# A change to a kernel

A Trainium2 kernel in raw Bass. Each change is traced through the code before it is run; then its result is given, and at the end why.

## The inputs

From the reference program:

~~~python
kernel_name = 'mk_gnn_resnorm_d1_gnn_r8_8547be'
_drawn_inputs = setup_inputs
def setup_inputs(seed: int=0):
    np.random.seed(seed)
    _w = jnp.asarray
    def _rec_inputs():
        import jax
        import jax.numpy as jnp
        _gk = jax.random.key(seed)
        x = -0.0001006 + 1 * jax.random.normal(jax.random.fold_in(_gk, 1), (12500, 96), jnp.float32)
        _s = jax.random.randint(jax.random.fold_in(_gk, 2), (200000,), 0, 12500, jnp.int32)
        _d = jax.random.randint(jax.random.fold_in(_gk, 3), (200000,), 0, 12500, jnp.int32)
        _loop = jnp.arange(12500, dtype=jnp.int32)
        src = jnp.concatenate([_s, _d, _loop])
        dst = jnp.concatenate([_d, _s, _loop])
        _o = jnp.argsort(dst, stable=True)
        src = src[_o]
        dst = dst[_o]
        edge_attr_96 = 5.93493e-05 + 1.00006 * jax.random.normal(jax.random.fold_in(_gk, 11), (412500, 96), jnp.float32)
        return (x, src, dst, edge_attr_96)
    x, src, dst, edge_attr_96 = _rec_inputs()
    def _L0_gnn_setup():
        import jax, jax.numpy as jnp
        import numpy as np
        N_NODES = 6250
        N_EDGES = 100000
        IN_DIM = 96
        NUM_HEADS = 8
        HEAD_DIM = IN_DIM // NUM_HEADS
        key = jax.random.key(seed)
        ks = jax.random.split(key, 11)
        s = 1.0 / np.sqrt(IN_DIM)
        return {'x': jax.random.normal(ks[0], (N_NODES, IN_DIM), dtype=jnp.float32), 'edge_index': jax.random.randint(ks[1], (2, N_EDGES), 0, N_NODES, dtype=jnp.int64), 'edge_attr': jax.random.normal(ks[2], (N_EDGES, IN_DIM), dtype=jnp.float32), 'Wq': jax.random.normal(ks[3], (IN_DIM, IN_DIM), dtype=jnp.float32) * s, 'bq': jax.random.normal(ks[4], (IN_DIM,), dtype=jnp.float32) * s, 'Wk': jax.random.normal(ks[5], (IN_DIM, IN_DIM), dtype=jnp.float32) * s, 'bk': jax.random.normal(ks[6], (IN_DIM,), dtype=jnp.float32) * s, 'We': jax.random.normal(ks[7], (IN_DIM, IN_DIM), dtype=jnp.float32) * s, 'be': jax.random.normal(ks[8], (IN_DIM,), dtype=jnp.float32) * s, 'Wv': jax.random.normal(ks[9], (IN_DIM, IN_DIM), dtype=jnp.float32) * s, 'bv': jax.random.normal(ks[10], (IN_DIM,), dtype=jnp.float32) * s}
    _L0_gnn_all = _L0_gnn_setup()
    _L0_gnn_in = {k: v for k, v in _L0_gnn_all.items() if k in ('Wq', 'bq', 'Wk', 'bk', 'We', 'be', 'Wv', 'bv')}
    del _L0_gnn_all
    return {'x': x, 'src': src, 'dst': dst, 'edge_attr_96': edge_attr_96, 'L0_gnn_Wq': _L0_gnn_in['Wq'], 'L0_gnn_bq': _L0_gnn_in['bq'], 'L0_gnn_Wk': _L0_gnn_in['Wk'], 'L0_gnn_bk': _L0_gnn_in['bk'], 'L0_gnn_We': _L0_gnn_in['We'], 'L0_gnn_be': _L0_gnn_in['be'], 'L0_gnn_Wv': _L0_gnn_in['Wv'], 'L0_gnn_bv': _L0_gnn_in['bv']}
def setup_inputs(seed=0):
    import zlib
    import numpy as np
    out = dict(_drawn_inputs(seed))
    spreads = {}
    factors = {}
    for name, (base, spread) in spreads.items():
        noise = np.random.default_rng([zlib.crc32(name.encode()), seed]).standard_normal(out[name].shape)
        drawn = base * np.exp(spread * noise) if base else spread * noise
        out[name] = jnp.asarray(drawn.astype(out[name].dtype))
    for name, factor in factors.items():
        out[name] = (out[name] * factor).astype(out[name].dtype)
    return out
~~~

## The kernel

This version passes the check below. Parts that the changes do not touch are left out, as marked.

~~~python
from contextlib import ExitStack
import concourse.bass as bass
from concourse import mybir
ALU = mybir.AluOpType
ACT = mybir.ActivationFunctionType
AX_X = mybir.AxisListType.X
F32 = mybir.dt.float32
BF16 = mybir.dt.bfloat16
I32 = mybir.dt.int32
I16 = mybir.dt.int16
P = 128
HEADS = 8
G = 4
CHUNK = P * G
WIN = 32
WIN_SHIFT = 5
PARTS = 3
SUM_LAG = 5
DEPTH = 4
MSG_RING = 8
OUT_RING = 8
TURN_DST = 9
SQ = 32
SEL = WIN * PARTS
SEL_READ = 106
SEL_LOAD = 102
RING = 8
HALF = RING // 2
EA_RING = 16
EA_GROUP = 8
EA_AHEAD = 12
IDX_RING = 16
IDX_GROUP = 4
IDX_AHEAD = 8
NP = 125
NP16 = 112
BATCH = 4
NOWHERE = -1.0e6
def at_least(engine, sem, value):
    if not (isinstance(value, int) and value <= 0):
        engine.wait_ge(sem, value)
def run_steps(engine, step, chunks, lag, round_values=None, lead=0, unroll=RING, ahead=0):
    rounds = (chunks - 1 - ahead) // unroll
    for s in range(-lead, unroll):
        step(s, s % unroll, None)
    with engine.Fori(1, rounds) as i:
        values = [None] * unroll if round_values is None else round_values(i)
        for u in range(unroll):
            step(i * unroll + u, u, values[u])
    for s in range(rounds * unroll, chunks + lag):
        step(s, s % unroll, None)
def run_batches(engine, step, batches, lag, shift=0, unroll=4):
    rounds = (batches - 1 - shift) // unroll
    for b in range(unroll + shift):
        step(b, b % unroll)
    with engine.Fori(1, rounds) as i:
        for u in range(unroll):
            step(i * unroll + u + shift, (u + shift) % unroll)
    for b in range(rounds * unroll + shift, batches + lag):
        step(b, b % unroll)
def gnn_kernel(nc, x, src, dst, edge_attr, Wq, bq, Wk, bk, We, be, Wv, bv, out):
    N, D = x.shape
    E = src.shape[0]
    HD = D // HEADS
    DA = D + 1
    DZ = D + HEADS
    C = (E + CHUNK - 1) // CHUNK
    FULL = E // CHUNK
    DUP = C * CHUNK - E
    NQ = 115
    NJ = FULL // NQ
    TILES = N // NP
    N_PAD = (N + WIN + P - 1) // P * P
    QSCALE = float(HD) ** -0.5
    EPS_LN = 1e-5
    assert NQ * NJ == FULL and FULL == C - 1 and NP * TILES == N
    BATCHES = TILES // BATCH
    assert TILES % BATCH == 0 and BATCHES % 4 == 1 and 1 << WIN_SHIFT == WIN
    assert N_PAD < 1 << 15 and SEL <= P
    assert G * D + WIN <= 512 and D % SQ == 0 and P % SQ == 0 and BATCH * max(DZ, NP) <= 512 and NQ * G <= 512 and BATCH % 2 == 0
    kv_dram = nc.dram_tensor("kv_table", (N, 2 * D), F32)
    q_dram = nc.dram_tensor("q_table", (N_PAD * PARTS, D), BF16)
    dst16_dram = nc.dram_tensor("dst_by_chunk", (C * CHUNK,), I16)
    base_dram = nc.dram_tensor("chunk_base", (C,), I32)
    extra_dram = nc.dram_tensor("chunk_extra_windows", (C,), I32)
    with ExitStack() as ctx:
        def sb(name, shape, dt=F32):
            return ctx.enter_context(nc.sbuf_tensor(name, shape, dt))
        def sem(name):
            return ctx.enter_context(nc.semaphore(name))
        iota_i = sb("iota_i", [P, P], I32)
        part_i = sb("part_i", [P, 1], I32)
        iota = sb("iota", [P, P])
        part = sb("part", [P, 1])
        sel_row_i = sb("sel_row_i", [P, 1], I32)
        sel_row = sb("sel_row", [P, 1])
        ident = sb("ident", [P, P])
        w_kvq = sb("w_kvq", [DA, 3 * D])
        w_e = sb("w_e", [DA, D])
        kv_mem = sb("kv_mem", [P, RING * G * 2 * D])
        kv = kv_mem[:, :].rearrange("p (c g d) -> p c g d", g=G, d=2 * D)
        x_in = kv_mem[:, 0:4 * BATCH * D].rearrange("p (u j d) -> p u j d", j=BATCH, d=D)
        kv_out = kv_mem[:, 4 * BATCH * D:12 * BATCH * D].rearrange("p (u j d) -> p u j d", j=BATCH, d=2 * D)
        ea_mem = sb("ea_mem", [P, EA_RING * CHUNK])
        ea = ea_mem[0:D, :].rearrange("p (c e) -> p c e", e=CHUNK)
        src_nat = ea_mem[0:NQ, 0:NJ * CHUNK]
        dst16 = ea_mem[0:NQ, NJ * CHUNK:NJ * CHUNK * 3 // 2].bitcast(I16)
        q_out = ea_mem[:, NJ * CHUNK * 3 // 2:NJ * CHUNK * 3 // 2 + 2 * BATCH * PARTS * D].bitcast(BF16).rearrange(
            "p (u j k d) -> p u j k d", j=BATCH, k=PARTS, d=D)
        msg_mem = sb("msg_mem", [P, MSG_RING * G * DZ])
        msg = msg_mem[:, :].rearrange("p (c g f) -> p c g f", g=G, f=DZ)
        q_rest = msg_mem[:, 0:2 * BATCH * D].rearrange("p (u j d) -> p u j d", j=BATCH, d=D)
        zero = sb("zero", [P, 1])
        pad_rows = sb("pad_rows", [N_PAD - N, PARTS * D], BF16)
        accT = sb("accT", [P, N_PAD])
        xT = accT[0:DA, 0:N]
        spare = sb("spare", [P, NJ * CHUNK])
        dst_nat = spare[0:NQ, 0:NJ * CHUNK]
        dst_end_row = kv_mem[0:1, 12 * BATCH * D:12 * BATCH * D + CHUNK].bitcast(I32)
        dst16_end = kv_mem[0:1, 12 * BATCH * D + CHUNK:12 * BATCH * D + CHUNK * 3 // 2].bitcast(I16)
        dst_end = sb("dst_end", [P, G], I32)
        src_end = sb("src_end", [P, G], I32)
        lohi = sb("lohi", [P, 4, NJ])
        lohi_i = sb("lohi_i", [P, 4, NJ], I32)
        lohi_end = sb("lohi_end", [1, 4])
        lohi_end_i = sb("lohi_end_i", [1, 4], I32)
        base_tab = sb("base_tab", [1, C], I32)
        extra_tab = sb("extra_tab", [1, C], I32)
        most = sb("most", [1, 1], I32)
        base_all = sb("base_all", [P, C], I32)
        minus_id = sb("minus_id", [SEL, C])
        rel = sb("rel", [P, C * G])
        src_tab = sb("src_tab", [P, C * G])
        dst_b = sb("dst_b", [SEL_LOAD, RING, CHUNK], I16)
        q_win = sb("q_win", [SEL_READ, RING, D], BF16)
        src_idx = sb("src_idx", [P, IDX_RING, G], I32)
        eaT = sb("eaT", [DA, DEPTH, CHUNK])
        away = sb("away", [SEL, 2, CHUNK], BF16)
        ohT = sb("ohT", [SEL, MSG_RING, CHUNK], BF16)
        oh = sb("oh", [P, DEPTH, G, WIN])
        kqe = sb("kqe", [P, G, D])
        raw_score = sb("raw_score", [P, G * HEADS])
        score = sb("score", [P, 2, G * HEADS])
        f_node_id = sb("f_node_id", [SEL, 1])
        f_ohT = away[:, 0, :]
        f_rel = sb("f_rel", [P, G])
        f_oh = oh[:, 0, :, :]
        x_res = spare[:, 0:4 * BATCH * D].rearrange("p (u j d) -> p u j d", j=BATCH, d=D)
        y = kv_mem[:, 0:OUT_RING * BATCH * D].rearrange("p (u j d) -> p u j d", j=BATCH, d=D)
        z_inv = sb("z_inv", [P, 2, BATCH, HEADS])
        y_stats = sb("y_stats", [P, 2, BATCH, 6])
        mean_var = sb("mean_var", [P, 2, BATCH, 2])
        eps = sb("eps", [P, 1])
        std = sb("std", [P, 2, BATCH])
        std_inv = sb("std_inv", [P, 2, BATCH])
        shift = sb("shift", [P, 2, BATCH])
        bank = [ctx.enter_context(nc.psum_tensor(f"bank{i}", [P, 512], F32)) for i in range(8)]
        e_ps = [bank[i][:, 0:G * D] for i in range(DEPTH)]
        sum_ps = [bank[i][0:DZ, G * D:G * D + WIN] for i in range(DEPTH)]
        q_ps = bank[DEPTH:2 * DEPTH]
# ... lines 161 to 201 left out
        ea_in = [sem(f"ea_in{i}") for i in range(EA_RING // EA_GROUP)]
# ... lines 203 to 209 left out
        ea_turned = sem("ea_turned")
# ... lines 211 to 219 left out
        f_ea_in = sem("f_ea_in")
# ... lines 221 to 224 left out
        f_turned = sem("f_turned")
# ... lines 226 to 260 left out
        NODE_PARTS = [(0, NP16), (NP16, NP)]
        def landed_half(engine, c, u):
            if isinstance(c, int):
                engine.wait_ge(dst_b_in[u // HALF], 16 * (c // RING + 1))
            else:
                engine.wait_ge(dst_b_in[u // HALF], (c - u) * (16 // RING) + 16)
        def landed(engine, sems, c, u, per_load):
            if isinstance(c, int):
                engine.wait_ge(sems[u], per_load * (c // RING + 1))
            else:
                engine.wait_ge(sems[u], (c - u) * (per_load // RING) + per_load)
        IN_TAB = "these tables hold a chunk's least destination and how many further windows it has"
        def load_bases(engine, first):
            return nc.values_load_multi_w_load_instructions(
                base_tab[0:1, bass.ds(first, RING)], engines=(engine.engine,), min_val=0, max_val=N - 1,
                skip_runtime_bounds_check_because=IN_TAB)[1]
        def taken(engine, sem, value=1):
            engine.wait_ge(sem, value)
            engine.sem_clear(sem)
        f_looked = sem("f_looked")
        def further_pass(engine, chunk, every=None):
            reach = engine.value_load(most[0:1, 0:1], min_val=0, max_val=N // WIN)
            with engine.If(reach > 0):
                with engine.Fori(0, C) as c:
                    if every is not None:
                        every(c)
                    extra = engine.value_load(extra_tab[0:1, bass.ds(c, 1)], min_val=0, max_val=N // WIN)
                    with engine.If(extra > 0):
                        chunk(c, extra)
                    engine.sem_inc(f_looked, 1)
        def wait_all(engine, sems):
            for u in range(4):
                engine.wait_ge(sems[u], 32 * ((BATCHES - u + 3) // 4))
        def wait_batch(engine, sems, b, u):
            ring = len(sems)
            engine.wait_ge(sems[u], 32 * (b // ring + 1) if isinstance(b, int) else (b - u) * (32 // ring) + 32)
        def within(node):
            return nc.s_assert_within(node, 0, N - 1, skip_runtime_bounds_check_because=
                                      "a chunk's windows end with the one that holds its greatest destination")
        def load_edges(engine, s, g):
            count = min(EA_GROUP, C - s) if isinstance(s, int) else EA_GROUP
            whole = count - 1 if isinstance(s, int) and s + count == C else count
            parts = [(s * CHUNK, g * EA_GROUP, whole)] + ([(E - CHUNK, g * EA_GROUP + whole, 1)] if whole < count else [])
            for edge, slot, chunks in parts:
                for k in range(0, D, SQ):
                    engine.dma_start(ea[k:k + SQ, slot:slot + chunks, :].rearrange("i c (b f) -> i (c b) f", f=SQ),
                                     edge_attr[bass.ds(edge, chunks * CHUNK), k:k + SQ].rearrange(
                                         "(b i) f -> i b f", i=SQ)).then_inc(ea_in[g], 16)
        def landed_edges(engine, c, u):
            if isinstance(c, int):
                last = c // EA_GROUP == (C - 1) // EA_GROUP
                engine.wait_ge(ea_in[u // EA_GROUP], 16 * (D // SQ) * (c // EA_RING + (2 if last else 1)))
            else:
                engine.wait_ge(ea_in[u // EA_GROUP], (c - u) * (16 * (D // SQ) // EA_RING) + 16 * (D // SQ))
        def load_destinations(engine, s, h):
            count = min(HALF, C - s) if isinstance(s, int) else HALF
            engine.dma_start(dst_b[:, h * HALF:h * HALF + count, :], dst16_dram[bass.ds(s * CHUNK, count * CHUNK)].rearrange(
                "(a c r) -> a c r", a=1, c=count).to_broadcast((SEL_LOAD, count, CHUNK))).then_inc(dst_b_in[h], 16)
        def load_x(engine, b, h):
            for lo, hi in NODE_PARTS:
                engine.dma_start(x_in[lo:hi, h, :, :], x_t[lo:hi, bass.ds(b * BATCH, BATCH), :]).then_inc(x_in_landed[h], 16)
        block = ctx.enter_context(nc.Block())
        @block.sync
        def _(sp):
            def node_batch(b, u):
                if not isinstance(b, int) or 4 <= b < BATCHES:
                    sp.wait_ge(x_turned, b - 3)
                    load_x(sp, b, u)
                if not isinstance(b, int) or b >= 3:
                    m, um = b - 3, (u - 3) % 4
                    sp.wait_ge(kv_evac, (m + 1) * 2)
                    for lo, hi in NODE_PARTS:
                        sp.dma_start(kv_t[lo:hi, bass.ds(m * BATCH, BATCH), :], kv_out[lo:hi, um, :, :]).then_inc(kv_stored[um], 16)
            for b in range(4):
                load_x(sp, b, b)
            sp.dma_start(w_e[0:D, :], We[:, :]).then_inc(w_e_in, 16)
            sp.dma_start(w_e[D:DA, :], be.rearrange("(a d) -> a d", a=1)).then_inc(w_e_in, 16)
            sp.wait_ge(pad_zeroed, 1)
            sp.dma_start(q_dram[N * PARTS:N_PAD * PARTS, :].rearrange("(n k) d -> n (k d)", k=PARTS), pad_rows[:, :]).then_inc(pad_stored, 16)
            run_batches(sp, node_batch, BATCHES, 3)
            def load_queries(u, base):
                sp.dma_start(q_win[:, u, :], q_dram[bass.ds(base * PARTS, SEL_READ), :]).then_inc(q_win_in[u], 16)
            def half_round(s, h, bases):
                sp.wait_ge(pe_step, s - HALF)
                sp.sem_inc(loads_allowed, 1)
                for k in range(min(HALF, C - s) if isinstance(s, int) else HALF):
                    base = sp.value_load(base_tab[0:1, bass.ds(s + k, 1)], min_val=0, max_val=N - 1) if bases is None else bases[k]
                    load_queries(h * HALF + k, base)
            sp.wait_ge(src_turned, NJ)
            sp.wait_ge(dst16_stored, 32)
            load_edges(sp, 0, 0)
            for h in range(2):
                load_destinations(sp, h * HALF, h)
            def store_queries(b, u):
                sp.wait_ge(q_parts_ready, b + 1)
                for lo, hi in NODE_PARTS:
                    sp.dma_start(q_t[lo:hi, bass.ds(b * BATCH, BATCH), :, :], q_out[lo:hi, u, :, :, :]).then_inc(q_stored[u], 16)
            run_batches(sp, store_queries, BATCHES, 0)
            sp.wait_ge(tabs_in, 48)
            sp.wait_ge(pad_stored, 16)
            wait_all(sp, q_stored)
            first_bases = load_bases(sp, 0)
            for u in range(RING):
                load_queries(u, first_bases[u])
            for g in range(1, EA_RING // EA_GROUP):
                load_edges(sp, g * EA_GROUP, g)
            rounds = (C - 1) // RING
            with sp.Fori(1, rounds) as i:
                bases = load_bases(sp, i * RING)
                for h in range(2):
                    half_round(i * RING + h * HALF, h, bases[h * HALF:(h + 1) * HALF])
            for s in range(rounds * RING, C, HALF):
                half_round(s, s // HALF % 2, None)
            sp.wait_ge(most_ready, 1)
            def first_edge_of(c):
                return nc.s_assert_within(c * CHUNK - (c // (C - 1)) * DUP, 0, E - CHUNK,
                                          skip_runtime_bounds_check_because="c is below C")
            def further(c, extra):
                base = sp.value_load(base_tab[0:1, bass.ds(c, 1)], min_val=0, max_val=N - 1)
                first_edge = first_edge_of(c)
                for k in range(0, D, SQ):
                    sp.dma_start(ea[k:k + SQ, 0, :].rearrange("i (b f) -> i b f", f=SQ),
                                 edge_attr[bass.ds(first_edge, CHUNK), k:k + SQ].rearrange("(b i) f -> i b f", i=SQ)).then_inc(f_ea_in, 16)
                sp.dma_start(dst_b[0:SEL, 0, :], dst16_dram[bass.ds(c * CHUNK, CHUNK)].rearrange(
                    "(a r) -> a r", a=1).to_broadcast((SEL, CHUNK))).then_inc(f_dst_in, 16)
                sp.dma_start(q_win[0:SEL, 0, :], q_dram[bass.ds(base * PARTS, SEL), :]).then_inc(f_q_win_in, 16)
                with sp.Fori(0, extra) as j:
                    taken(sp, f_load_go)
                    row = within(base + (j + 1) * WIN)
                    sp.dma_start(q_win[0:SEL, 0, :], q_dram[bass.ds(row * PARTS, SEL), :]).then_inc(f_q_win_in, 16)
                taken(sp, f_chunk_done)
            def load_res(b, u):
                for lo, hi in NODE_PARTS:
                    sp.dma_start(x_res[lo:hi, u, :, :], x_t[lo:hi, bass.ds(b * BATCH, BATCH), :]).then_inc(x_res_in[u], 16)
            sp.wait_ge(score_ready, 1)
            for b in range(4):
# ... lines 397 to 399 left out
            def output(b, u):
                if not isinstance(b, int) or 1 <= b and b + 3 < BATCHES:
                    sp.wait_ge(res_added, b)
                    load_res(b + 3, (u + 3) % 4)
                if not isinstance(b, int) or b >= 2:
                    v = (u - 2) % OUT_RING
                    sp.wait_ge(y_ready, b - 1)
                    for lo, hi in NODE_PARTS:
                        sp.dma_start(out_t[lo:hi, bass.ds((b - 2) * BATCH, BATCH), :], y[lo:hi, v, :, :]).then_inc(y_stored[v], 16)
            run_batches(sp, output, BATCHES, 2, 4, OUT_RING)
            for u in range(OUT_RING):
                sp.wait_ge(y_stored[u], 32 * ((BATCHES - u + OUT_RING - 1) // OUT_RING))
        @block.gpsimd
        def _(pool):
            nc.gpsimd.iota(iota_i[:, :], pattern=[[1, P]], base=0, channel_multiplier=0).then_inc(iota_made, 1)
            nc.gpsimd.iota(part_i[:, :], pattern=[[0, 1]], base=0, channel_multiplier=1).then_inc(iota_made, 1)
            pool.wait_ge(iota_made, 2)
            nc.gpsimd.iota(sel_row_i[:, :], pattern=[[0, 1]], base=0,
                           channel_multiplier=(512 + PARTS - 1) // PARTS).then_inc(iota_made, 1)
            pool.wait_ge(iota_made, 3)
            nc.gpsimd.memset(xT[D:DA, 0:4 * BATCH * NP], 1.0).then_inc(ones_ready, 1)
# ... lines 421 to 433 left out
            pool.wait_ge(ones_ready, 2)
            nc.gpsimd.memset(eaT[D:DA, :, :], 1.0).then_inc(ones_ready, 1)
            pool.wait_ge(ones_ready, 3)
            nc.gpsimd.memset(accT[:, N:N_PAD], 0.0).then_inc(acc_zeroed, 1)
            pool.wait_ge(acc_zeroed, 1)
            pool.wait_ge(dst_in, 32)
            nc.gpsimd.tensor_copy(dst_nat, dst_nat.bitcast(I32)).then_inc(dst_float, 1)
            pool.wait_ge(dst_float, 1)
            nc.gpsimd.tensor_copy(dst16, dst_nat).then_inc(dst16_made, 1)
            pool.wait_ge(dst16_made, 1)
            pool.wait_ge(ends_in, 32)
            nc.gpsimd.tensor_copy(dst16_end, dst_end_row).then_inc(dst16_made, 1)
            pool.wait_ge(dst16_made, 2)
            pool.dma_start(dst16_dram[0:FULL * CHUNK].rearrange("(q r) -> q r", q=NQ), dst16).then_inc(dst16_stored, 16)
            pool.dma_start(dst16_dram[FULL * CHUNK:C * CHUNK].rearrange("(a r) -> a r", a=1), dst16_end).then_inc(dst16_stored, 16)
            pool.wait_ge(src_in, 32)
            nc.gpsimd.tensor_copy(src_nat, src_nat.bitcast(I32)).then_inc(src_float, 1)
            pool.wait_ge(range_ready, 1)
            pool.dma_start(base_dram[0:FULL].rearrange("(q j) -> q j", j=NJ), lohi_i[0:NQ, 0, :]).then_inc(range_stored, 16)
            pool.dma_start(extra_dram[0:FULL].rearrange("(q j) -> q j", j=NJ), lohi_i[0:NQ, 3, :]).then_inc(range_stored, 16)
            pool.dma_start(base_dram[FULL:C].rearrange("(a r) -> a r", a=1), lohi_end_i[:, 0:1]).then_inc(range_stored, 16)
            pool.dma_start(extra_dram[FULL:C].rearrange("(a r) -> a r", a=1), lohi_end_i[:, 3:4]).then_inc(range_stored, 16)
            pool.wait_ge(range_stored, 64)
            pool.dma_start(base_tab[:, :], base_dram.rearrange("(a c) -> a c", a=1)).then_inc(tabs_in, 16)
            pool.dma_start(extra_tab[:, :], extra_dram.rearrange("(a c) -> a c", a=1)).then_inc(tabs_in, 16)
            pool.dma_start(base_all[:, :], base_dram.rearrange("(a c) -> a c", a=1).to_broadcast((P, C))).then_inc(tabs_in, 16)
            wait_all(pool, kv_stored)
            def step(s, u, _):
                slot = u % RING
                at_least(pool, msg_ready, s - RING + 1)
                if u % IDX_GROUP == 0:
                    pool.wait_ge(src_copied, s + IDX_GROUP if not isinstance(s, int) else min(s + IDX_GROUP, C))
                pool.sem_inc(slots_taken, 1)
                for g in range(G):
                    pool.indirect_dma_start(kv[:, slot, g, :], None, kv_dram[:, :],
                                            bass.IndirectOffsetOnAxis(ap=src_idx[:, u, g:g + 1], axis=0)
                                            ).then_inc(kv_in[slot], 16)
            run_steps(pool, step, C, 0, unroll=IDX_RING)
            def gather(c):
                taken(pool, f_src_in)
                for g in range(G):
                    pool.indirect_dma_start(kv[:, 0, g, :], None, kv_dram[:, :],
                                            bass.IndirectOffsetOnAxis(ap=src_idx[:, 0, g:g + 1], axis=0)
                                            ).then_inc(f_kv_in, 16)
            def further(c, extra):
                pool.sem_inc(f_looked, 1)
            pool.wait_ge(most_ready, 1)
            further_pass(pool, further, gather)
            def finish(b, u):
                if not isinstance(b, int) or b < BATCHES:
                    pool.wait_ge(y_attended, b + 1)
                    wait_batch(pool, x_res_in, b, u % 4)
                    nc.gpsimd.tensor_tensor(y[0:NP, u, :, :], y[0:NP, u, :, :], x_res[0:NP, u % 4, :, :], ALU.add).then_inc(res_added, 1)
                if not isinstance(b, int) or b >= 2:
                    w = u % 2
                    pool.wait_ge(std_inverted, b - 1)
                    nc.gpsimd.tensor_tensor(shift[0:NP, w, :], zero[0:NP, 0:1].to_broadcast((NP, BATCH)), mean_var[0:NP, w, :, 0],
                                            ALU.subtract).then_inc(mean_negated, 1)
                    pool.wait_ge(mean_negated, b - 1)
                    nc.gpsimd.tensor_tensor(shift[0:NP, w, :], shift[0:NP, w, :], std_inv[0:NP, w, :], ALU.mult).then_inc(coef_ready, 1)
            run_batches(pool, finish, BATCHES, 2, 0, OUT_RING)
        @block.tensor
        def _(pe):
# ... lines 497 to 521 left out
            def turn(j, nat, ps, turned):
                for g in range(G):
                    last = nc.tensor.transpose(ps[:, g * NQ:(g + 1) * NQ],
                                               nat[:, j * CHUNK + g * P:j * CHUNK + (g + 1) * P], ident[0:NQ, 0:NQ])
                last.then_inc(turned, 1)
# ... lines 527 to 537 left out
            def query_batch(b, u):
                at_least(pe, q_first_off, b - 3)
                for j in range(BATCH):
                    last = nc.tensor.matmul(bank[2 + u][0:NP, j * D:(j + 1) * D], xT[:, (b * BATCH + j) * NP:(b * BATCH + j + 1) * NP],
                                            w_kvq[:, 2 * D:3 * D], start=True, stop=True)
                last.then_inc(q_done, 1)
# ... lines 544 to 552 left out
            def step(s, u, _):
# ... lines 554 to 556 left out
                if projecting:
                    pe.wait_ge(ea_turned, s + 1)
                    for g in range(G):
                        if g == 1:
# ... lines 561 to 575 left out
            def further(c, extra):
                def add_queries(first):
                    taken(pe, f_ohT_built)
                    taken(pe, f_q_win_in, 16)
                    for g in range(G):
                        last = nc.tensor.matmul(q_ps[0][:, g * D:(g + 1) * D], away[:, 0, g * P:(g + 1) * P], q_win[0:SEL, 0, :],
                                                start=first and g == 0, stop=(g == G - 1), skip_group_check=True)
                    last.then_inc(f_q_added, 1)
                taken(pe, f_turned)
                for g in range(G):
                    last = nc.tensor.matmul(e_ps[0][:, g * D:(g + 1) * D], eaT[:, 0, g * P:(g + 1) * P], w_e[:, :],
                                            start=True, stop=True)
                last.then_inc(f_e_ready, 1)
                add_queries(True)
                with pe.Fori(0, extra) as j:
                    add_queries(False)
                taken(pe, f_msg_ready)
                with pe.Fori(0, extra) as j:
                    taken(pe, f_oh_built)
                    for g in range(G):
                        last = nc.tensor.matmul(sum_ps[1], msg[:, 0, g, :], oh[:, 0, g, :],
                                                start=(g == 0), stop=(g == G - 1))
                    last.then_inc(f_sums_ready, 1)
                    taken(pe, f_acc_added)
                pe.sem_inc(f_chunk_done, 1)
                pe.sem_inc(f_chunk_done_act, 1)
# ... lines 602 to 605 left out
            def turn_back(b, u):
                h = u % 2
                at_least(pe, y_attended, b - 1)
                for j in range(BATCH):
                    last = nc.tensor.transpose(bank[h][0:NP, j * DZ:(j + 1) * DZ], acc_cols[:, b * BATCH + j, :], ident[0:DZ, 0:DZ])
                last.then_inc(acc_turned, 1)
# ... lines 612 to 614 left out
        def _(act):
            for k, (w, b) in enumerate(((Wk, bk), (Wv, bv), (Wq, bq))):
                act.dma_start(w_kvq[0:D, k * D:(k + 1) * D], w[:, :]).then_inc(w_kvq_in, 16)
                act.dma_start(w_kvq[D:DA, k * D:(k + 1) * D],
                              b.rearrange("(a d) -> a d", a=1)).then_inc(w_kvq_in, 16)
            def node_batch(b, u):
                h = u % 2
                if not isinstance(b, int) or b < BATCHES:
                    act.wait_ge(x_turned, b + 1)
                    nc.scalar.copy(xT[0:D, bass.ds(b * (BATCH * NP), BATCH * NP)], bank[h][0:D, 0:BATCH * NP]).then_inc(x_copied, 1)
                if not isinstance(b, int) or b >= 1:
                    m, um = b - 1, (u - 1) % 4
                    if not isinstance(b, int) or m >= 4:
                        wait_batch(act, kv_stored, m - 4, um)
                    for k in range(2):
                        act.wait_ge(kv_done, m * 2 + k + 1)
                        nc.scalar.copy(kv_out[0:NP, um, 2 * k:2 * k + 2, :],
                                       bank[2 + 2 * (1 - h) + k][0:NP, 0:4 * D].rearrange("p (j d) -> p j d", d=2 * D)).then_inc(kv_evac, 1)
            run_batches(act, node_batch, BATCHES, 1, 1)
            def copy_sources(s, u):
                count = max(0, min(IDX_GROUP, C - s)) if isinstance(s, int) else IDX_GROUP
                if count > 0:
                    nc.scalar.copy(src_idx[:, u:u + count, :], src_tab[:, bass.ds(s * G, count * G)].rearrange(
                        "p (c g) -> p c g", g=G)).then_inc(src_copied, count)
            act.wait_ge(src_made, NJ + 1)
            for s in range(0, IDX_AHEAD, IDX_GROUP):
                copy_sources(s, s)
            def query_batch(b, u):
                if not isinstance(b, int) or b < BATCHES:
                    act.wait_ge(q_done, b + 1)
                    if not isinstance(b, int) or b >= 4:
                        wait_batch(act, q_stored, b - 4, u)
                    nc.scalar.copy(q_out[0:NP, u, :, 0, :], bank[2 + u][0:NP, 0:BATCH * D].rearrange(
                        "p (j d) -> p j d", d=D)).then_inc(q_first, 1)
# ... lines 649 to 651 left out
                if not isinstance(b, int) or b >= 1:
                    act.wait_ge(q_first_off, b)
                    nc.scalar.copy(q_out[0:NP, (u - 1) % 4, :, 1, :], q_rest[0:NP, (u - 1) % 2, :, :]).then_inc(q_second, 1)
            act.wait_ge(zero_set, 1)
            run_batches(act, query_batch, BATCHES, 1, 1)
            act.wait_ge(node_id_ready, 1)
            def step(s, u, _):
                m, t, w = s - 1, s + DEPTH, (u + DEPTH) % RING
                if not isinstance(s, int) or 0 <= m < C:
                    act.wait_ge(score_ready, m + 1)
                    nc.scalar.activation(msg[:, (u - 1) % MSG_RING, :, D:DZ],
                                         score[:, (u - 1) % 2, :].rearrange("p (g h) -> p g h", g=G), ACT.Exp).then_inc(exp_done, 1)
                if not isinstance(s, int) or t < C:
                    if w % HALF == 0:
                        landed_half(act, t, w)
                    nc.scalar.activation(away[:, u % 2, :], dst_b[0:SEL, w, :], ACT.Abs,
                                         bias=minus_id[:, bass.ds(t, 1)]).then_inc(away_done, 1)
                    act.wait_ge(away_done, t + 1)
                    nc.scalar.activation(ohT[:, w, :], away[:, u % 2, :], ACT.Relu, bias=1.0, scale=-1.0).then_inc(ohT_built, 1)
                    if w % HALF == HALF - 1 and (not isinstance(t, int) or t + HALF + 1 < C):
                        load_destinations(act, t + HALF + 1, w // HALF)
                if u % IDX_GROUP == 0 and (not isinstance(s, int) or s >= 0):
                    copy_sources(s + IDX_AHEAD, (u + IDX_AHEAD) % IDX_RING)
                if u % EA_GROUP == EA_AHEAD % EA_GROUP and (not isinstance(s, int) or 0 <= s and s + EA_AHEAD < C):
                    load_edges(act, s + EA_AHEAD, (u + EA_AHEAD) % EA_RING // EA_GROUP)
            run_steps(act, step, C, 1, lead=DEPTH, unroll=IDX_RING, ahead=EA_AHEAD + EA_GROUP)
            def further(c, extra):
                taken(act, f_score_ready)
                nc.scalar.activation(msg[:, 0, :, D:DZ], score[:, 0, :].rearrange("p (g h) -> p g h", g=G),
                                     ACT.Exp).then_inc(f_exp_done, 1)
                taken(act, f_chunk_done_act)
            def sources(c):
                nc.scalar.copy(src_idx[:, 0, :], src_tab[:, bass.ds(c * G, G)]).then_inc(f_src_in, 1)
                act.wait_ge(f_kv_in, (c + 1) * (16 * G))
            act.wait_ge(most_ready, 1)
            further_pass(act, further, sources)
            act.wait_ge(eps_set, 1)
            def output(b, u):
                if not isinstance(b, int) or 1 <= b <= BATCHES:
                    h = (u - 1) % 2
                    act.wait_ge(var_ready, b)
                    nc.scalar.activation(std[0:NP, h, :], mean_var[0:NP, h, :, 1], ACT.Sqrt, bias=eps[0:NP, 0:1]).then_inc(rooted, 1)
                if not isinstance(b, int) or b >= 2:
                    v = (u - 2) % OUT_RING
                    act.wait_ge(coef_ready, b - 1)
                    for j in range(BATCH):
                        last = nc.scalar.activation(y[0:NP, v, j, :], y[0:NP, v, j, :], ACT.Identity,
                                                    scale=std_inv[0:NP, v % 2, j:j + 1], bias=shift[0:NP, v % 2, j:j + 1])
                    last.then_inc(y_ready, 1)
            run_batches(act, output, BATCHES, 2, 0, OUT_RING)
        @block.vector
        def _(dve):
            nc.vector.memset(eps[:, :], EPS_LN).then_inc(eps_set, 1)
            nc.vector.memset(zero[:, :], 0.0).then_inc(zero_set, 1)
            dve.wait_ge(iota_made, 3)
            nc.vector.tensor_copy(iota[:, :], iota_i[:, :]).then_inc(ident_step, 1)
            nc.vector.tensor_copy(part[:, :], part_i[:, :]).then_inc(ident_step, 1)
            nc.vector.tensor_scalar(sel_row_i[:, :], sel_row_i[:, :], 9, None, ALU.logical_shift_right).then_inc(ident_step, 1)
# ... lines 710 to 715 left out
            dve.wait_ge(dst_float, 1)
            nc.vector.tensor_reduce(lohi[0:NQ, 0, :], rows, AX_X, ALU.min).then_inc(range_step, 1)
            nc.vector.tensor_reduce(lohi[0:NQ, 1, :], rows, AX_X, ALU.max).then_inc(range_step, 1)
            dve.wait_ge(ends_in, 32)
            nc.vector.tensor_reduce(lohi_end[:, 0:1], dst_end_row, AX_X, ALU.min).then_inc(range_step, 1)
            nc.vector.tensor_reduce(lohi_end[:, 1:2], dst_end_row, AX_X, ALU.max).then_inc(range_step, 1)
            dve.wait_ge(range_step, 4)
            nc.vector.tensor_copy(lohi_i[0:NQ, 0, :], lohi[0:NQ, 0, :]).then_inc(range_step, 1)
            nc.vector.tensor_tensor(lohi_i[0:NQ, 2, :], lohi[0:NQ, 1, :], lohi[0:NQ, 0, :], ALU.subtract).then_inc(range_step, 1)
            nc.vector.tensor_copy(lohi_end_i[:, 0:1], lohi_end[:, 0:1]).then_inc(range_step, 1)
            nc.vector.tensor_tensor(lohi_end_i[:, 2:3], lohi_end[:, 1:2], lohi_end[:, 0:1], ALU.subtract).then_inc(range_step, 1)
            dve.wait_ge(range_step, 8)
            nc.vector.tensor_scalar(lohi_i[0:NQ, 3, :], lohi_i[0:NQ, 2, :], WIN_SHIFT, None, ALU.logical_shift_right).then_inc(range_step, 1)
            dve.wait_ge(range_step, 9)
            nc.vector.tensor_scalar(lohi_end_i[:, 3:4], lohi_end_i[:, 2:3], WIN_SHIFT, None, ALU.logical_shift_right).then_inc(range_ready, 1)
# ... lines 731 to 742 left out
            dve.wait_ge(tabs_in, 48)
            nc.vector.tensor_reduce(most[:, :], extra_tab[:, :], AX_X, ALU.max).then_inc(most_ready, 1)
            dve.wait_ge(most_ready, 1)
            dve.wait_ge(rel_made, NJ + 1)
            nc.vector.tensor_scalar(minus_id[:, :], base_all[0:SEL, :], sel_row[0:SEL, 0:1], -1.0,
                                    ALU.add, ALU.mult).then_inc(node_id_ready, 1)
# ... lines 749 to 756 left out
            def query_batch(b, u):
                if not isinstance(b, int) or b < BATCHES:
                    dve.wait_ge(q_first, b + 1)
                    at_least(dve, q_parts_ready, b - 1)
                    nc.vector.tensor_tensor(q_rest[0:NP, u % 2, :, :], bank[2 + u][0:NP, 0:BATCH * D].rearrange("p (j d) -> p j d", d=D),
                                            q_out[0:NP, u, :, 0, :], ALU.subtract).then_inc(q_first_off, 1)
                    if u % 2 == 0:
                        nc.vector.memset(accT[:, b * BATCH * NP:(b + 1) * BATCH * NP], 0.0).then_inc(acc_zeroed, 1)
                if not isinstance(b, int) or b >= 1:
                    dve.wait_ge(q_second, b)
                    nc.vector.tensor_tensor(q_out[0:NP, (u - 1) % 4, :, 2, :], q_rest[0:NP, (u - 1) % 2, :, :],
                                            q_out[0:NP, (u - 1) % 4, :, 1, :], ALU.subtract).then_inc(q_parts_ready, 1)
            for b in range(BATCHES + 1):
                query_batch(b, b % 4)
            dve.wait_ge(acc_zeroed, 1 + BATCHES)
            def step(s, u, base):
# ... lines 773 to 801 left out
                    nc.vector.tensor_tensor(msg[:, um % MSG_RING, :, 0:D].rearrange("p g (h d) -> p g h d", d=HD),
                                            kv[:, um, :, D:2 * D].rearrange("p g (h d) -> p g h d", d=HD),
                                            msg[:, um % MSG_RING, :, D:DZ].unsqueeze(3).to_broadcast((P, G, HEADS, HD)),
                                            ALU.mult).then_inc(msg_ready, 1)
                if scores:
                    dve.wait_ge(kqe_done, a + 1)
                    nc.vector.tensor_reduce(raw_score[:, :], kqe[:, :, :].rearrange("p g (h d) -> p (g h) d", d=HD),
                                            AX_X, ALU.add).then_inc(heads_summed, 1)
                if not isinstance(s, int) or t < C:
                    w = (u + DEPTH) % EA_RING
                    if w % EA_GROUP == 0:
                        landed_edges(dve, t, w)
                    nc.vector.transpose(eaT[0:D, v, :], ea[:, w, :]).then_inc(ea_turned, 1)
                if scores:
                    dve.wait_ge(heads_summed, a + 1)
                    nc.vector.tensor_scalar(score[:, ua % 2, :], raw_score[:, :], -5.0, 5.0, ALU.max, ALU.min).then_inc(score_ready, 1)
            run_steps(dve, step, C, SUM_LAG, lambda i: [base for k in range(2) for base in load_bases(dve, i * EA_RING + k * RING - SUM_LAG)],
                      lead=DEPTH, unroll=EA_RING, ahead=DEPTH + EA_GROUP)
            def further(c, extra):
                base = dve.value_load(base_tab[0:1, bass.ds(c, 1)], min_val=0, max_val=N - 1)
                def find_queries():
                    taken(dve, f_id_set)
                    nc.vector.tensor_tensor(f_ohT, dst_b[0:SEL, 0, :], f_node_id[:, 0:1].to_broadcast((SEL, CHUNK)),
                                            ALU.is_equal).then_inc(f_ohT_built, 1)
                    taken(dve, f_q_added)
                nc.vector.tensor_scalar(f_node_id[:, :], minus_id[:, bass.ds(c, 1)], -1.0, None, ALU.mult).then_inc(f_id_set, 1)
                taken(dve, f_ea_in, 16 * (D // SQ))
                nc.vector.transpose(eaT[0:D, 0, :], ea[:, 0, :]).then_inc(f_turned, 1)
                taken(dve, f_dst_in, 16)
                find_queries()
                with dve.Fori(0, extra) as j:
                    dve.sem_inc(f_load_go, 1)
                    nc.vector.tensor_scalar(f_node_id[:, :], f_node_id[:, :], float(WIN), None, ALU.add).then_inc(f_id_set, 1)
                    find_queries()
                dve.wait_ge(f_kv_in, (c + 1) * (16 * G))
                nc.vector.tensor_tensor(kqe[:, :, :], kv[:, 0, :, 0:D],
                                        q_ps[0][:, 0:G * D].rearrange("p (g d) -> p g d", g=G), ALU.mult).then_inc(f_kq_done, 1)
                taken(dve, f_kq_done)
                taken(dve, f_e_ready)
                nc.vector.tensor_tensor(kqe[:, :, :], kqe[:, :, :],
                                        e_ps[0].rearrange("p (g d) -> p g d", g=G), ALU.mult).then_inc(f_kqe_done, 1)
                taken(dve, f_kqe_done)
                nc.vector.tensor_reduce(raw_score[:, :], kqe[:, :, :].rearrange("p g (h d) -> p (g h) d", d=HD),
                                        AX_X, ALU.add).then_inc(f_heads_summed, 1)
                taken(dve, f_heads_summed)
                nc.vector.tensor_scalar(score[:, 0, :], raw_score[:, :], -5.0, 5.0, ALU.max, ALU.min).then_inc(f_score_ready, 1)
                taken(dve, f_exp_done)
                nc.vector.tensor_tensor(msg[:, 0, :, 0:D].rearrange("p g (h d) -> p g h d", d=HD),
                                        kv[:, 0, :, D:2 * D].rearrange("p g (h d) -> p g h d", d=HD),
                                        msg[:, 0, :, D:DZ].unsqueeze(3).to_broadcast((P, G, HEADS, HD)),
                                        ALU.mult).then_inc(f_msg_ready, 1)
                nc.vector.tensor_copy(f_rel[:, :], rel[:, bass.ds(c * G, G)]).then_inc(f_rel_set, 1)
                taken(dve, f_rel_set)
                with dve.Fori(0, extra) as j:
                    nc.vector.tensor_scalar(f_rel[:, :], f_rel[:, :], float(-WIN), None, ALU.add).then_inc(f_rel_set, 1)
                    taken(dve, f_rel_set)
                    nc.vector.tensor_tensor(f_oh, iota[:, 0:WIN].unsqueeze(1).to_broadcast((P, G, WIN)),
                                            f_rel[:, :].unsqueeze(2).to_broadcast((P, G, WIN)),
                                            ALU.is_equal).then_inc(f_oh_built, 1)
                    taken(dve, f_sums_ready)
                    acc = accT[0:DZ, bass.ds(within(base + (j + 1) * WIN), WIN)]
                    nc.vector.tensor_tensor(acc, sum_ps[1], acc, ALU.add).then_inc(f_acc_added, 1)
# ... lines 864 to 903 left out
_INS = ['x', 'src', 'dst', 'edge_attr_96', 'L0_gnn_Wq', 'L0_gnn_bq', 'L0_gnn_Wk', 'L0_gnn_bk',
        'L0_gnn_We', 'L0_gnn_be', 'L0_gnn_Wv', 'L0_gnn_bv']
def kernel(**inputs):
# ... lines 907 to 912 left out
    for name in _INS:
        a = _np.ascontiguousarray(inputs[name])
        arrays[f"in_{name}_dram"] = a
        args.append(nc.dram_tensor(f"in_{name}_dram", a.shape, _mybir.dt.from_np(a.dtype), kind="ExternalInput").ap())
    args.append(nc.dram_tensor("out_0_dram", inputs["x"].shape, _mybir.dt.float32, kind="ExternalOutput").ap())
# ... lines 918 to 921 left out
~~~

## The check

Each version is built for the chip and then run in the instruction-level simulator with its race detector on. The run must end, and the outputs must be finite and agree with the reference within bounds. A version can fail by a data race, a semaphore race, a deadlock, NaN or inf, wrong values, a read of memory that it has not written, or a refusal by the build. The simulator fills memory that was never written with NaN and refuses most reads of bytes that still belong to an earlier tile.

## Change 1, to the kernel above

~~~diff
--- before.py
+++ after.py
@@ -21,14 +21,15 @@
 OUT_RING = 8
 TURN_DST = 9
 SQ = 32
+RUN = CHUNK // SQ
 SEL = WIN * PARTS
 SEL_READ = 106
 SEL_LOAD = 102
 RING = 8
 HALF = RING // 2
-EA_RING = 16
-EA_GROUP = 8
-EA_AHEAD = 12
+EA_RING = 8
+EA_GROUP = 4
+EA_AHEAD = 8
 IDX_RING = 16
 IDX_GROUP = 4
 IDX_AHEAD = 8
@@ -88,7 +89,6 @@
             return ctx.enter_context(nc.sbuf_tensor(name, shape, dt))
         def sem(name):
             return ctx.enter_context(nc.semaphore(name))
-        iota_i = sb("iota_i", [P, P], I32)
         part_i = sb("part_i", [P, 1], I32)
         iota = sb("iota", [P, P])
         part = sb("part", [P, 1])
@@ -101,11 +101,14 @@
         kv = kv_mem[:, :].rearrange("p (c g d) -> p c g d", g=G, d=2 * D)
         x_in = kv_mem[:, 0:4 * BATCH * D].rearrange("p (u j d) -> p u j d", j=BATCH, d=D)
         kv_out = kv_mem[:, 4 * BATCH * D:12 * BATCH * D].rearrange("p (u j d) -> p u j d", j=BATCH, d=2 * D)
-        ea_mem = sb("ea_mem", [P, EA_RING * CHUNK])
-        ea = ea_mem[0:D, :].rearrange("p (c e) -> p c e", e=CHUNK)
+        iota_i = kv_mem[:, 12 * BATCH * D + CHUNK * 3 // 2:12 * BATCH * D + CHUNK * 3 // 2 + P].bitcast(I32)
+        ea_mem = sb("ea_mem", [P, EA_RING * RUN * D])
+        ea = ea_mem[0:D, :].rearrange("p (c b f) -> p c b f", b=RUN, f=D)
+        ea_runs = ea_mem[0:D, :].rearrange("p (c e) -> p c e", e=RUN * D)
         src_nat = ea_mem[0:NQ, 0:NJ * CHUNK]
         dst16 = ea_mem[0:NQ, NJ * CHUNK:NJ * CHUNK * 3 // 2].bitcast(I16)
-        q_out = ea_mem[:, NJ * CHUNK * 3 // 2:NJ * CHUNK * 3 // 2 + 2 * BATCH * PARTS * D].bitcast(BF16).rearrange(
+        dst_nat = ea_mem[0:NQ, EA_RING * RUN * D - NJ * CHUNK:EA_RING * RUN * D]
+        q_out = ea_mem[:, EA_GROUP * RUN * D:EA_GROUP * RUN * D + 2 * BATCH * PARTS * D].bitcast(BF16).rearrange(
             "p (u j k d) -> p u j k d", j=BATCH, k=PARTS, d=D)
         msg_mem = sb("msg_mem", [P, MSG_RING * G * DZ])
         msg = msg_mem[:, :].rearrange("p (c g f) -> p c g f", g=G, f=DZ)
@@ -114,8 +117,6 @@
         pad_rows = sb("pad_rows", [N_PAD - N, PARTS * D], BF16)
         accT = sb("accT", [P, N_PAD])
         xT = accT[0:DA, 0:N]
-        spare = sb("spare", [P, NJ * CHUNK])
-        dst_nat = spare[0:NQ, 0:NJ * CHUNK]
         dst_end_row = kv_mem[0:1, 12 * BATCH * D:12 * BATCH * D + CHUNK].bitcast(I32)
         dst16_end = kv_mem[0:1, 12 * BATCH * D + CHUNK:12 * BATCH * D + CHUNK * 3 // 2].bitcast(I16)
         dst_end = sb("dst_end", [P, G], I32)
@@ -125,10 +126,12 @@
         lohi_end = sb("lohi_end", [1, 4])
         lohi_end_i = sb("lohi_end_i", [1, 4], I32)
         base_tab = sb("base_tab", [1, C], I32)
-        extra_tab = sb("extra_tab", [1, C], I32)
-        most = sb("most", [1, 1], I32)
-        base_all = sb("base_all", [P, C], I32)
-        minus_id = sb("minus_id", [SEL, C])
+        base_all = msg_mem[:, 2 * BATCH * D:2 * BATCH * D + C].bitcast(I32)
+        id_mem = sb("id_mem", [P, C])
+        minus_id = id_mem[0:SEL, :]
+        extra_tab = id_mem[SEL:SEL + 1, :].bitcast(I32)
+        most_mem = sb("most", [P, 1], I32)
+        most = most_mem[SEL:SEL + 1, :]
         rel = sb("rel", [P, C * G])
         src_tab = sb("src_tab", [P, C * G])
         dst_b = sb("dst_b", [SEL_LOAD, RING, CHUNK], I16)
@@ -145,7 +148,7 @@
         f_ohT = away[:, 0, :]
         f_rel = sb("f_rel", [P, G])
         f_oh = oh[:, 0, :, :]
-        x_res = spare[:, 0:4 * BATCH * D].rearrange("p (u j d) -> p u j d", j=BATCH, d=D)
+        x_res = sb("x_res", [P, 4 * BATCH * D])[:, :].rearrange("p (u j d) -> p u j d", j=BATCH, d=D)
         y = kv_mem[:, 0:OUT_RING * BATCH * D].rearrange("p (u j d) -> p u j d", j=BATCH, d=D)
         z_inv = sb("z_inv", [P, 2, BATCH, HEADS])
         y_stats = sb("y_stats", [P, 2, BATCH, 6])
@@ -297,15 +300,19 @@
         def within(node):
             return nc.s_assert_within(node, 0, N - 1, skip_runtime_bounds_check_because=
                                       "a chunk's windows end with the one that holds its greatest destination")
+        def edge_runs(edge, chunks, k):
+            return edge_attr[bass.ds(edge, chunks * CHUNK), :].rearrange("(c i b) f -> i c (b f)", i=SQ, b=RUN)[
+                :, :, k:k + (RUN - 1) * D + SQ]
         def load_edges(engine, s, g):
             count = min(EA_GROUP, C - s) if isinstance(s, int) else EA_GROUP
             whole = count - 1 if isinstance(s, int) and s + count == C else count
             parts = [(s * CHUNK, g * EA_GROUP, whole)] + ([(E - CHUNK, g * EA_GROUP + whole, 1)] if whole < count else [])
             for edge, slot, chunks in parts:
                 for k in range(0, D, SQ):
-                    engine.dma_start(ea[k:k + SQ, slot:slot + chunks, :].rearrange("i c (b f) -> i (c b) f", f=SQ),
-                                     edge_attr[bass.ds(edge, chunks * CHUNK), k:k + SQ].rearrange(
-                                         "(b i) f -> i b f", i=SQ)).then_inc(ea_in[g], 16)
+                    engine.dma_start(ea_runs[k:k + SQ, slot:slot + chunks, 0:(RUN - 1) * D + SQ],
+                                     edge_runs(edge, chunks, k)).then_inc(ea_in[g], 16)
+        def squares(slot):
+            return ea[:, slot, :, 0:SQ]
         def landed_edges(engine, c, u):
             if isinstance(c, int):
                 last = c // EA_GROUP == (C - 1) // EA_GROUP
@@ -362,8 +369,7 @@
             first_bases = load_bases(sp, 0)
             for u in range(RING):
                 load_queries(u, first_bases[u])
-            for g in range(1, EA_RING // EA_GROUP):
-                load_edges(sp, g * EA_GROUP, g)
+            load_edges(sp, EA_GROUP, 1)
             rounds = (C - 1) // RING
             with sp.Fori(1, rounds) as i:
                 bases = load_bases(sp, i * RING)
@@ -379,8 +385,7 @@
                 base = sp.value_load(base_tab[0:1, bass.ds(c, 1)], min_val=0, max_val=N - 1)
                 first_edge = first_edge_of(c)
                 for k in range(0, D, SQ):
-                    sp.dma_start(ea[k:k + SQ, 0, :].rearrange("i (b f) -> i b f", f=SQ),
-                                 edge_attr[bass.ds(first_edge, CHUNK), k:k + SQ].rearrange("(b i) f -> i b f", i=SQ)).then_inc(f_ea_in, 16)
+                    sp.dma_start(ea_runs[k:k + SQ, 0:1, 0:(RUN - 1) * D + SQ], edge_runs(first_edge, 1, k)).then_inc(f_ea_in, 16)
                 sp.dma_start(dst_b[0:SEL, 0, :], dst16_dram[bass.ds(c * CHUNK, CHUNK)].rearrange(
                     "(a r) -> a r", a=1).to_broadcast((SEL, CHUNK))).then_inc(f_dst_in, 16)
                 sp.dma_start(q_win[0:SEL, 0, :], q_dram[bass.ds(base * PARTS, SEL), :]).then_inc(f_q_win_in, 16)
@@ -673,6 +678,8 @@
                 if u % IDX_GROUP == 0 and (not isinstance(s, int) or s >= 0):
                     copy_sources(s + IDX_AHEAD, (u + IDX_AHEAD) % IDX_RING)
                 if u % EA_GROUP == EA_AHEAD % EA_GROUP and (not isinstance(s, int) or 0 <= s and s + EA_AHEAD < C):
+                    if isinstance(s, int) and s == 0:
+                        act.wait_ge(ea_turned, EA_GROUP)
                     load_edges(act, s + EA_AHEAD, (u + EA_AHEAD) % EA_RING // EA_GROUP)
             run_steps(act, step, C, 1, lead=DEPTH, unroll=IDX_RING, ahead=EA_AHEAD + EA_GROUP)
             def further(c, extra):
@@ -811,12 +818,12 @@
                     w = (u + DEPTH) % EA_RING
                     if w % EA_GROUP == 0:
                         landed_edges(dve, t, w)
-                    nc.vector.transpose(eaT[0:D, v, :], ea[:, w, :]).then_inc(ea_turned, 1)
+                    nc.vector.transpose(eaT[0:D, v, :].rearrange("d (i b) -> d b i", b=RUN), squares(w)).then_inc(ea_turned, 1)
                 if scores:
                     dve.wait_ge(heads_summed, a + 1)
                     nc.vector.tensor_scalar(score[:, ua % 2, :], raw_score[:, :], -5.0, 5.0, ALU.max, ALU.min).then_inc(score_ready, 1)
-            run_steps(dve, step, C, SUM_LAG, lambda i: [base for k in range(2) for base in load_bases(dve, i * EA_RING + k * RING - SUM_LAG)],
-                      lead=DEPTH, unroll=EA_RING, ahead=DEPTH + EA_GROUP)
+            run_steps(dve, step, C, SUM_LAG, lambda i: [base for k in range(2) for base in load_bases(dve, i * IDX_RING + k * RING - SUM_LAG)],
+                      lead=DEPTH, unroll=IDX_RING, ahead=DEPTH + EA_GROUP)
             def further(c, extra):
                 base = dve.value_load(base_tab[0:1, bass.ds(c, 1)], min_val=0, max_val=N - 1)
                 def find_queries():
@@ -826,7 +833,7 @@
                     taken(dve, f_q_added)
                 nc.vector.tensor_scalar(f_node_id[:, :], minus_id[:, bass.ds(c, 1)], -1.0, None, ALU.mult).then_inc(f_id_set, 1)
                 taken(dve, f_ea_in, 16 * (D // SQ))
-                nc.vector.transpose(eaT[0:D, 0, :], ea[:, 0, :]).then_inc(f_turned, 1)
+                nc.vector.transpose(eaT[0:D, 0, :].rearrange("d (i b) -> d b i", b=RUN), squares(0)).then_inc(f_turned, 1)
                 taken(dve, f_dst_in, 16)
                 find_queries()
                 with dve.Fori(0, extra) as j:
~~~

### Trace

1. The diff, hunk by hunk.
- Constants: `RUN` = 16; `EA_RING` 16→8, `EA_GROUP` 8→4, `EA_AHEAD` 12→8.
- `iota_i` loses its own tensor.
- `iota_i` becomes a view of `kv_mem`; `ea_mem` grows to 8·16·96 = 12288 floats; new views `ea`, `ea_runs`; `dst_nat` and `q_out` are placed in `ea_mem`.
- `spare` is removed.
- `base_all` moves into `msg_mem`; `minus_id` and `extra_tab` share `id_mem`; `extra_tab` and `most` sit on partition 96.
- `x_res` gets its own tensor.
- `edge_runs`, new `load_edges` DMA, `squares`; semaphore `ea_in`.
- SP loads group 1 by a single call.
- SP `further` uses the new DMA; `f_ea_in`.
- ACT waits `ea_turned >= 4` at s = 0.
- DVE transpose gets new patterns; the loop names `IDX_RING`.
- DVE `further` transpose likewise.

2. Sizes. E = 412500, C = 806, FULL = 805, NJ = 7, N_PAD = 12544, BATCHES = 25. Several deciding lines are left out (the `src_nat`/`dst_nat` loads, PE's `turn` calls and step, DVE lines 710–715, 731–742, 749–756 and 773–801); nothing is assumed of them.

3. Space, bytes per partition. Added: `ea_mem` 49152 − 32768 = 16384, `x_res` 6144. Removed: `spare` 14336, `iota_i` 512, `extra_tab` 3224, `base_all` 3224. Net growth 1232.
The new total: `accT` 50176, `ea_mem` 49152, `kv_mem` 24576, `msg_mem` 13312, `rel` and `src_tab` 25792, `dst_b` 8192, `eaT` 8192, `ohT` 8192, `x_res` 6144, `base_tab` and `id_mem` 6448, `away` 2048, `oh` 2048, `q_win` 1536, `kqe` 1536, `w_kvq` 1152, `iota` and `ident` 1024, `pad_rows` 576, `w_e` 384, `src_idx` 256, `score` 256, `z_inv` 256, `lohi` pair 224, `y_stats` 192, `raw_score` 128: 211792. The rest: 160 for `mean_var`, `std`, `std_inv`, `shift`; 80 for five 16-byte tensors; 28 for seven 4-byte tensors. Sum 212060.
The Trainium skill, "SBUF — State Buffer", gives about 208 KiB usable, 212992 bytes. The margin against that round figure is 932 bytes before padding, and it fits unless alignment takes most of that.

4. `ea_mem` layout in floats: `src_nat` [0, 3584), `dst16` [3584, 5376), `q_out` [6144, 8448), `dst_nat` [8704, 12288). These are disjoint. A slot is 1536 floats, so group 0 is [0, 6144) and group 1 is [6144, 12288).
Does `load_edges(sp, 0, 0)` overwrite live data? It covers `src_nat` and `dst16`, after `sp.wait_ge(src_turned, NJ)` and `sp.wait_ge(dst16_stored, 32)`. It ends at 4608 + 1472 = 6080, short of `q_out`.

5. Does the group 1 load hit live `q_out` or `dst_nat`? `wait_all(sp, q_stored)` closes `q_out`. For `dst_nat`, Pool's read precedes `dst16_stored`. DVE's min/max precede `range_ready`, hence `tabs_in` 48, which SP waits on. PE's turn of the destinations lies in left-out lines; `q_parts_ready` comes from DVE's `query_batch`, issued after `dve.wait_ge(rel_made, NJ + 1)`, and `q_stored` follows it. The printed chain shows no gap.

6. `iota_i` takes `kv_mem` [5376, 5504), just past `dst16_end` [5120, 5376) and inside 6144. Pool writes it and DVE reads it after `iota_made >= 3`. The first overwrite is the gather to slot 7, after `wait_all(pool, kv_stored)`, downstream of PE's transposes with `ident`.

7. `base_all` takes `msg_mem` [768, 1574), after `q_rest` [0, 768). It is written by a DMA counted in `tabs_in` and read by the `minus_id` instruction after `tabs_in` 48. ACT's first Exp into `msg` follows `act.wait_ge(node_id_ready, 1)`, and DVE's message write waits downstream of scores. Other readers would be in left-out lines.

8. Partition 96. `minus_id` holds partitions 0–95 and `extra_tab` partition 96, so they are disjoint. The `tensor_reduce` reads and writes from partition 96, a quadrant start, with one tensor input. `extra_tab` is written by Pool's DMA before `tabs_in` 48, and `most` by the reduce before `most_ready`. On a `value_load` from partition 96 the Trainium skill does not say; this stays a build risk.

9. Data layout. DMA k puts on partition k+i the run starting at element k of edge 16i, 1472 long; for k = 64 it ends at 1536, the row end. Position 96b+f holds feature k+f of edge 16i+b, and the largest read is 15·96+31 = 1471, all written. The DVE transpose works in 32×32 blocks (the Trainium skill, "VectorE: DVE Perf Modes"), so block b gives out[k+f, b, i]. The pattern `"d (i b) -> d b i"` stores that at column 16i+b, the natural edge order. Each DMA of a full group has 32×4 descriptors on a side.

10. `ea_in` counts, 48 per group load. Integer case: t = 0 waits `ea_in[0]` 48, t = 4 `ea_in[1]` 48, t = 8 `ea_in[0]` 96. In the loop `w = (u + DEPTH) % 8` and the wait is (t − w)·6 + 48; t = 404 has w = 4, giving 2448 = 51·48, and chunk 404 is load 51 of group 1.
ACT has rounds = (805 − 12)//16 = 49, so its loop ends at s = 783 and loads at most chunks 788–791. At s = 796, chunk 804 has count 2, whole 1, two parts, into group 804 % 8 // 4 = 1. DVE waits 48·(100 + 2) = 4896, and loads are 100 plus 2. DVE's rounds = (805 − 8)//16 = 49 leaves t = 804 in the integer tail. The counts agree.

11. Is a group reloaded while DVE still transposes it? At step s, ACT loads chunks s+8.. over chunks s..s+3, so it needs `ea_turned >= s + 4`. At s = 0 the new wait gives 4. Can it deadlock? DVE's lead steps −4..−1 transpose chunks 0–3 and need only SP's load of group 0.
For s ≥ 4 the only wait on DVE is `act.wait_ge(score_ready, m + 1)`, that is `score_ready >= s`, the score of chunk s−1. The old code loaded s+12 into a ring of 16, over chunks s−4..s+3, the same upper bound with the same wait. DVE transposes t = s′ + 4, so chunk s+3 is transposed at DVE step s−1. The index `a` is left out; if a ≤ s′, score s−1 is issued at step s−1 or later, after that transpose on DVE's queue. The Trainium skill, "PSUM — Partial Sum Buffer", calls the VectorE queue strict FIFO; that is issue order, and no printed wait on `ea_turned >= s + 4` exists.

12. The old code overwrote only at s = 4, 12, …; the new one adds s = 8, 16, … with the same relation between score and transpose, and s = 0 with its own wait. The reload does not come too late: DVE needs chunk s+8 at step s+4, after score s−1. One load per semaphore is in flight, since the next waits for the transposes that follow landing.

13. `further`: three DMAs give `f_ea_in` 48, matched by `taken(dve, f_ea_in, 16 * (D // SQ))`; the transpose reads only written positions of slot 0. `x_res` alone in its tensor drops an alias and adds no hazard.

14. Weighing. No certain fault was found. The riskiest new access is ACT's reload of group 0 at s = 0, closed by `act.wait_ge(ea_turned, EA_GROUP)`; later reloads rest on `score_ready`. Possible but unshown: a refusal over the 932-byte margin, the partition 96 `value_load` or the strided transpose output, then a race on `dst_nat` through left-out lines. The forecast is a pass.

Verdict before the run: it passes the check (chance of passing: 66 in 100).

### Result

The version passed the check. It also gave the right result on a Trainium2 chip.

## Why change 1 passed

A near version failed with a data race:

~~~text
RaceCondition: Single-core race (core 0)
WRITE(ea_mem) without proper synchronization with prior op READ(ea_mem) which is DVE instruction #103, but this WRITE is only synchronized with DVE instructions through #99. The current op is SDMA packets on HWDGE queue of Activation (qActDynamicHW) engines 0,1,2,3,4,5,6,7,8,9,10,11,12,13,14,15 (#7 on engine 0).
Prior Instruction I-4027 : DVE StreamTranspose wait:S[ea_in0]>=48 out=[dt.float32@eaT_set:[[2048, 96], [1, 16], [16, 32]]] in=[dt.float32@ea_mem_set:[[12288, 96], [96, 16], [1, 32]]]  update:S[ea_turned]++1
[cut]
~~~

From that version to this one:

~~~diff
--- before.py
+++ after.py
@@ -679,4 +679,6 @@
                     copy_sources(s + IDX_AHEAD, (u + IDX_AHEAD) % IDX_RING)
                 if u % EA_GROUP == EA_AHEAD % EA_GROUP and (not isinstance(s, int) or 0 <= s and s + EA_AHEAD < C):
+                    if isinstance(s, int) and s == 0:
+                        act.wait_ge(ea_turned, EA_GROUP)
                     load_edges(act, s + EA_AHEAD, (u + EA_AHEAD) % EA_RING // EA_GROUP)
             run_steps(act, step, C, 1, lead=DEPTH, unroll=IDX_RING, ahead=EA_AHEAD + EA_GROUP)
~~~

The ring of edge attributes shrank to `EA_RING` = 8 with `EA_AHEAD` = 8, so ACT's reload condition `u % EA_GROUP == EA_AHEAD % EA_GROUP` now holds at s = 0. That load brings chunks 8–11 into group 0, slots 0–3, which DVE transposes in its lead steps −4 to −1. The rule, from the code and the message: a DMA may overwrite a slot only after a wait that covers the transpose reading it.

At s = 0, m = −1, so `act.wait_ge(score_ready, m + 1)` is skipped. The last printed ACT wait on DVE is `node_id_ready`, raised before those transposes. The near version shows this: a write of `ea_mem` from ACT's HWDGE queue against I-4027, the transpose waiting `ea_in0 >= 48`, which is chunk 0 (DVE #103, synchronized only through #99). `act.wait_ge(ea_turned, EA_GROUP)` holds the load until four transposes have completed.

In the old kernel the first reload came at s = 4, behind `score_ready >= 4`. Reloads at s ≥ 4 still rest on that wait, likely because DVE issues the score of chunk s−1 after the transpose of chunk s+3; the index `a` is not printed.

The trace in hindsight. Steps 11 and 14 decided it: they named the reload at s = 0 and the wait on `ea_turned` that closes it. Step 10 holds: the loop's last load is at s = 780 and brings chunks 788–791. Step 3 is false in one count: there are eight 4-byte tensors, not seven (`part_i`, `part`, `sel_row_i`, `sel_row`, `zero`, `most`, `f_node_id`, `eps`), so the sum is 212064, and of about 212,800 usable bytes the margin is about 770, not the 932 that step 14 repeats. Steps 5, 7 and 11 rested on left-out lines (PE's turn of `dst_nat`, other readers of `base_all`, the index `a`). The result settles the margin of about 770 bytes, the `value_load` from partition 96, the strided transpose output, and the ordering of `dst_nat` and of reloads at s ≥ 4.

To carry over. When a ring's size, group or look-ahead changes, recompute the first step at which a reload fires and check which wait is actually executed there, since a guard such as `0 <= m` can skip the wait that protects later trips.
